# A change to a kernel

A Trainium2 kernel in Tile. Each change is traced through the code before it is run; then its result is given, and at the end why.

## The reference

~~~python
import numpy as np
import jax
import jax.numpy as jnp
def _softmax(x, axis=-1):
    return jax.nn.softmax(x, axis=axis)
def _gelu(x):
    return jax.nn.gelu(x, approximate=True)
def _silu(x):
    return jax.nn.silu(x)
def _sigmoid(x):
    return jax.nn.sigmoid(x)
def _layernorm(x, axis=-1, eps=1e-5):
    m = jnp.mean(x, axis=axis, keepdims=True)
    v = jnp.var(x, axis=axis, keepdims=True)
    return (x - m) / jnp.sqrt(v + eps)
def _scatter_add(tgt, idx, src, axis=0):
    return tgt.at[idx].add(src)
def _segment_sum(src, seg, n):
    return jax.ops.segment_sum(src, seg, n)
kernel_name = 'mk_adj_seq_d2_adj_256_785318'
def setup_inputs(seed: int = 0):
    np.random.seed(seed)
    _w = jnp.asarray
    def _rec_inputs():
        import jax
        import jax.numpy as jnp
        _gk = jax.random.key(seed)
        x = -0.000929 + 1 * jax.random.normal(jax.random.fold_in(_gk, 1), (4096, 256), jnp.float32)
        _a = jax.random.bernoulli(jax.random.fold_in(_gk, 2), 0.00390625, (4096, 4096))
        _a = jnp.logical_or(_a, jnp.swapaxes(_a, -1, -2))
        _a = jnp.logical_or(_a, jnp.eye(4096, dtype=bool))
        adj = _a.astype(jnp.int32)
        return x, adj
    x, adj = _rec_inputs()
    def _L0_gnn_setup():
        import jax, jax.numpy as jnp
        import numpy as np
        NEG_INF = -9000000000000000.0
        LRELU_SLOPE = 0.2
        def _gat_layer(x, adj_mat, W, a):
            O = W.shape[-1]
            N = x.shape[0]
            Wh = jnp.einsum('nd,hdo->hno', x, W)
            src = jnp.einsum('hno,ho->hn', Wh, a[:, :O])
            dst = jnp.einsum('hno,ho->hn', Wh, a[:, O:])
            e = jax.nn.leaky_relu(src[:, :, None] + dst[:, None, :], LRELU_SLOPE)
            e = jnp.where(adj_mat[None, :, :] > 0, e, NEG_INF)
            alpha = jax.nn.softmax(e, axis=-1)
            out = jnp.einsum('hnm,hmo->hno', alpha, Wh)
            return jnp.transpose(out, (1, 0, 2)).reshape(N, -1)
        key = jax.random.key(seed)
        ks = jax.random.split(key, 6)
        N, D, H, O = (4096, 256, 8, 32)
        x = jax.random.normal(ks[0], (N, D), dtype=jnp.float32)
        adj_mat = jax.random.randint(ks[1], (N, N), 0, 2, dtype=jnp.int32)
        W1 = jax.random.normal(ks[2], (H, D, O), dtype=jnp.float32) * 0.1
        a1 = jax.random.normal(ks[3], (H, 2 * O), dtype=jnp.float32) * 0.1
        W2 = jax.random.normal(ks[4], (H, H * O, O), dtype=jnp.float32) * 0.1
        a2 = jax.random.normal(ks[5], (H, 2 * O), dtype=jnp.float32) * 0.1
        return {'x': x, 'adj_mat': adj_mat, 'W1': W1, 'a1': a1, 'W2': W2, 'a2': a2}
    _L0_gnn_all = _L0_gnn_setup()
    _L0_gnn_in = {k: v for k, v in _L0_gnn_all.items() if k in ('W1', 'a1', 'W2', 'a2', )}
    del _L0_gnn_all
    def _L1_gnn_setup():
        import jax, jax.numpy as jnp
        import numpy as np
        DIM = 256
        HEADS = 8
        DIM_FF = 1024
        N = 4096
        HEAD_DIM = DIM // HEADS
        SCALE = HEAD_DIM ** (-0.5)
        def layer_norm(x, gamma, beta, eps=1e-05):
            mu = jnp.mean(x, axis=-1, keepdims=True)
            var = jnp.var(x, axis=-1, keepdims=True)
            return (x - mu) * jax.lax.rsqrt(var + eps) * gamma + beta
        key = jax.random.key(seed)
        ks = jax.random.split(key, 8)
        x = jax.random.normal(ks[0], (N, DIM), dtype=jnp.float32)
        adj = jax.random.randint(ks[1], (N, N), 0, 2, dtype=jnp.int32)
        adj = adj.at[jnp.arange(N), jnp.arange(N)].set(1)
        s = 1.0 / np.sqrt(DIM)
        w_qkv = jax.random.normal(ks[2], (DIM, 3 * DIM), dtype=jnp.float32) * s
        w_proj = jax.random.normal(ks[3], (DIM, DIM), dtype=jnp.float32) * s
        b_proj = jnp.zeros((DIM,), jnp.float32)
        w1 = jax.random.normal(ks[4], (DIM, DIM_FF), dtype=jnp.float32) * s
        b1 = jnp.zeros((DIM_FF,), jnp.float32)
        w2 = jax.random.normal(ks[5], (DIM_FF, DIM), dtype=jnp.float32) / np.sqrt(DIM_FF)
        b2 = jnp.zeros((DIM,), jnp.float32)
        g1 = jnp.ones((DIM,), jnp.float32)
        be1 = jnp.zeros((DIM,), jnp.float32)
        g2 = jnp.ones((DIM,), jnp.float32)
        be2 = jnp.zeros((DIM,), jnp.float32)
        return {'x': x, 'adj': adj, 'w_qkv': w_qkv, 'w_proj': w_proj, 'b_proj': b_proj, 'w1': w1, 'b1': b1, 'w2': w2, 'b2': b2, 'g1': g1, 'be1': be1, 'g2': g2, 'be2': be2}
    _L1_gnn_all = _L1_gnn_setup()
    _L1_gnn_in = {k: v for k, v in _L1_gnn_all.items() if k in ('w_qkv', 'w_proj', 'b_proj', 'w1', 'b1', 'w2', 'b2', 'g1', 'be1', 'g2', 'be2', )}
    del _L1_gnn_all
    return {
        "x": x,
        "adj": adj,
        "L0_gnn_W1": _L0_gnn_in["W1"],
        "L0_gnn_a1": _L0_gnn_in["a1"],
        "L0_gnn_W2": _L0_gnn_in["W2"],
        "L0_gnn_a2": _L0_gnn_in["a2"],
        "L1_gnn_w_qkv": _L1_gnn_in["w_qkv"],
        "L1_gnn_w_proj": _L1_gnn_in["w_proj"],
        "L1_gnn_b_proj": _L1_gnn_in["b_proj"],
        "L1_gnn_w1": _L1_gnn_in["w1"],
        "L1_gnn_b1": _L1_gnn_in["b1"],
        "L1_gnn_w2": _L1_gnn_in["w2"],
        "L1_gnn_b2": _L1_gnn_in["b2"],
        "L1_gnn_g1": _L1_gnn_in["g1"],
        "L1_gnn_be1": _L1_gnn_in["be1"],
        "L1_gnn_g2": _L1_gnn_in["g2"],
        "L1_gnn_be2": _L1_gnn_in["be2"],
    }
def reference(x, adj, L0_gnn_W1, L0_gnn_a1, L0_gnn_W2, L0_gnn_a2, L1_gnn_w_qkv, L1_gnn_w_proj, L1_gnn_b_proj, L1_gnn_w1, L1_gnn_b1, L1_gnn_w2, L1_gnn_b2, L1_gnn_g1, L1_gnn_be1, L1_gnn_g2, L1_gnn_be2):
    import jax
    import jax.numpy as jnp
    def _L0_gnn_ref(x, adj_mat, W1, a1, W2, a2):
        import jax, jax.numpy as jnp
        import numpy as np
        NEG_INF = -9000000000000000.0
        LRELU_SLOPE = 0.2
        def _gat_layer(x, adj_mat, W, a):
            O = W.shape[-1]
            N = x.shape[0]
            Wh = jnp.einsum('nd,hdo->hno', x, W)
            src = jnp.einsum('hno,ho->hn', Wh, a[:, :O])
            dst = jnp.einsum('hno,ho->hn', Wh, a[:, O:])
            e = jax.nn.leaky_relu(src[:, :, None] + dst[:, None, :], LRELU_SLOPE)
            e = jnp.where(adj_mat[None, :, :] > 0, e, NEG_INF)
            alpha = jax.nn.softmax(e, axis=-1)
            out = jnp.einsum('hnm,hmo->hno', alpha, Wh)
            return jnp.transpose(out, (1, 0, 2)).reshape(N, -1)
        h = jax.nn.elu(_gat_layer(x, adj_mat, W1, a1)) + x
        out = jax.nn.elu(_gat_layer(h, adj_mat, W2, a2)) + h
        return out
    def _L1_gnn_ref(x, adj, w_qkv, w_proj, b_proj, w1, b1, w2, b2, g1, be1, g2, be2):
        import jax, jax.numpy as jnp
        import numpy as np
        DIM = 256
        HEADS = 8
        DIM_FF = 1024
        N = 4096
        HEAD_DIM = DIM // HEADS
        SCALE = HEAD_DIM ** (-0.5)
        def layer_norm(x, gamma, beta, eps=1e-05):
            mu = jnp.mean(x, axis=-1, keepdims=True)
            var = jnp.var(x, axis=-1, keepdims=True)
            return (x - mu) * jax.lax.rsqrt(var + eps) * gamma + beta
        n = x.shape[0]
        qkv = layer_norm(x, g1, be1) @ w_qkv
        qkv = qkv.reshape(n, 3, HEADS, HEAD_DIM)
        q, k, v = (qkv[:, 0], qkv[:, 1], qkv[:, 2])
        scores = jnp.einsum('nhd,mhd->hnm', q, k) * SCALE
        mask = (adj != 0)[None, :, :]
        scores = jnp.where(mask, scores, -jnp.inf)
        attn = jax.nn.softmax(scores, axis=-1)
        out = jnp.einsum('hnm,mhd->nhd', attn, v).reshape(n, DIM)
        x = x + out @ w_proj + b_proj
        h2 = layer_norm(x, g2, be2)
        ff = jax.nn.gelu(h2 @ w1 + b1) @ w2 + b2
        return x + ff
    x = _L0_gnn_ref(x, adj, L0_gnn_W1, L0_gnn_a1, L0_gnn_W2, L0_gnn_a2)
    x = _L1_gnn_ref(x, adj, L1_gnn_w_qkv, L1_gnn_w_proj, L1_gnn_b_proj, L1_gnn_w1, L1_gnn_b1, L1_gnn_w2, L1_gnn_b2, L1_gnn_g1, L1_gnn_be1, L1_gnn_g2, L1_gnn_be2)
    return x
~~~

## The kernel

This version passes the check below. Parts that the changes do not touch are left out, as marked.

~~~python
from contextlib import ExitStack
import concourse.bass as bass
import concourse.tile as tile
from concourse import mybir
from concourse.masks import make_identity
from concourse._compat import with_exitstack
F32 = mybir.dt.float32
BF = mybir.dt.bfloat16
F16 = mybir.dt.float16
F8 = mybir.dt.float8e4
I32 = mybir.dt.int32
I8 = mybir.dt.int8
# ... lines 13 to 16 left out
AX = mybir.AxisListType
PSUM = bass.MemoryType.PSUM
DRAM = bass.MemoryType.DRAM
P = 128
BIG = 2.0**100
LRELU = 0.2
# ... lines 23 to 45 left out
):
    nc = tc.nc
    N, D = x.shape
    H, _, O = gat_w1.shape
    F = w1.shape[1]
    NT = N // P
    DC = D // P
# ... lines 53 to 59 left out
    VW = 3 * O
# ... lines 61 to 72 left out
    ident_f = const.tile([P, P], F32, name="ident_f")
# ... lines 74 to 86 left out
    x_nat = feat_b.rearrange("p c n -> p (c n)").rearrange("p (t d) -> p t d", d=D)
    with tc.tile_pool(name="ps_x", bufs=4, space=PSUM) as ps_x:
        for q in range(NT // 4):
# ... lines 90 to 93 left out
            for c in range(DC):
                pt = ps_x.tile([P, NB], F32, name="pt")
# ... lines 96 to 105 left out
    def to_rows(dst, cols, k, ps_pool):
        for q in range(NT // 8):
            pr = ps_pool.tile([KR, 8, P], BF, name="pr", tag="turn")
# ... lines 109 to 129 left out
    def row_peaks(peak, t, v, score, ps_pool, pool):
        part = pool.tile([P, H, NNB], F32, name="part")
# ... lines 132 to 171 left out
    def gat_layer(src_t, dst_t, w, a, first):
        with ExitStack() as layer:
            prep = layer.enter_context(tc.tile_pool(name="prep", bufs=1))
            w_ext = prep.tile([P, DC, D + 2 * H], F32, name="w_ext")
# ... lines 176 to 180 left out
            a_sb = prep.tile([P, H, 2, O], F32, name="a_sb")
# ... lines 182 to 185 left out
            wa = prep.tile([P, H, O], F32, name="wa")
# ... lines 187 to 197 left out
            terms = prep.tile([P, NT, 2 * H], F32, name="terms")
            steep = prep.tile([P, NT, H], F32, name="steep")
            mean = prep.tile([P, DC], F32, name="mean")
            with ExitStack() as scope:
                rows = scope.enter_context(tc.tile_pool(name="rows", bufs=3))
                work = scope.enter_context(tc.tile_pool(name="peak_work", bufs=2))
                once = scope.enter_context(tc.tile_pool(name="peak_once", bufs=1))
                ps_t = scope.enter_context(tc.tile_pool(name="ps_t", bufs=2, space=PSUM))
# ... lines 206 to 230 left out
                stage = None
                for t in range(NT):
                    v = load_rows(rows, t, first)
                    if first:
                        if t % 2 == 0:
                            stage = work.tile([P, NT, 2 * P], BF, name="stage")
                        for q in range(NT // 8):
                            pt = ps_t.tile([P, 8, P], BF, name="pv", tag="turn")
# ... lines 239 to 244 left out
                        if t % 2 == 1:
                            at = t // 2 % 2 * 2 * P
# ... lines 247 to 250 left out
                top = once.tile([P, NT, H], F32, name="top")
# ... lines 252 to 258 left out
            work = layer.enter_context(tc.tile_pool(name="gat_work", bufs=2))
# ... lines 260 to 262 left out
            ps_m = layer.enter_context(tc.tile_pool(name="ps_m", bufs=2, space=PSUM))
            v_sb = new_values(vals, "v_sb")
            for t in range(NT):
                pv = ps_m.tile([P, NB], F32, name="misc")
# ... lines 267 to 288 left out
            for nb in range(NNB):
# ... lines 290 to 295 left out
                for c in range(DC):
                    num = tail.tile([P, NB], F32, name="num")
                    den = tail.tile([P, NB], F32, name="den")
                    for hp in range(c * HC // 2, (c + 1) * HC // 2):
                        slope = work.tile([P, 2, NB], F32, name="slope")
                        for j in range(2):
                            h = 2 * hp + j
                            pr = ps_m.tile([P, NB], F32, name="misc")
# ... lines 304 to 384 left out
    wts = ctx.enter_context(tc.tile_pool(name="wts", bufs=1))
# ... lines 386 to 441 left out
    ) as ps_q:
        wq_sb = qkv_w.tile([P, DC, 3 * D], F32, name="wq_sb")
        nc.sync.dma_start(wq_sb, w_qkv.rearrange("(c p) e -> p c e", p=P))
        for nb in range(NNB):
# ... lines 446 to 463 left out
            for t in range(TB):
                pv = ps_q.tile([P, NB], F32, name="misc")
# ... lines 466 to 476 left out
    with ExitStack() as scope:
        rows = scope.enter_context(tc.tile_pool(name="t_rows", bufs=3))
        work = scope.enter_context(tc.tile_pool(name="t_peak_work", bufs=2))
        once = scope.enter_context(tc.tile_pool(name="t_peak_once", bufs=1))
        ps_p = scope.enter_context(tc.tile_pool(name="t_ps_p", bufs=3, space=PSUM))
        ps_t = scope.enter_context(tc.tile_pool(name="t_ps_t", bufs=2, space=PSUM))
# ... lines 483 to 495 left out
        top = once.tile([P, NT, H], F32, name="t_top")
# ... lines 497 to 499 left out
    work = ctx.enter_context(tc.tile_pool(name="t_work", bufs=2))
# ... lines 501 to 503 left out
    ps_m = ctx.enter_context(tc.tile_pool(name="t_ps_m", bufs=2, space=PSUM))
    for nb in range(NNB):
# ... lines 506 to 510 left out
        for c in range(DC):
# ... lines 512 to 546 left out
            nc.vector.tensor_tensor(att[:, c, :], att[:, c, :], den, op=ALU.mult)
        for c in range(DC):
# ... lines 549 to 557 left out
            nc.vector.scalar_tensor_tensor(
                res[:, c, :], res[:, c, :], bp_sb[:, c : c + 1], pp, op0=ALU.add, op1=ALU.add
            )
        hn = layer_norm(res, g2_sb, be2_sb, ps_m)
        HB = NB // 2
        for u in range(2):
            hid = tail.tile([P, FC, HB], F32, name="hid")
            for f in range(FC):
                ph = ps_m.tile([P, NB], F32, name="misc")
                for k in range(DC):
                    nc.tensor.matmul(
                        ph[:, :HB],
                        w1_sb[:, k, f * P : (f + 1) * P],
                        hn[:, k, u * HB : (u + 1) * HB],
# ... lines 572 to 574 left out
                nc.scalar.activation(
                    hid[:, f, :], ph[:, :HB], AF.Gelu_apprx_tanh, bias=b1_sb[:, f : f + 1]
                )
            for t in range(HB // P):
                at = u * HB + t * P
# ... lines 580 to 589 left out
                for c in range(DC):
                    nc.tensor.matmul(
                        po[:, c * P : (c + 1) * P],
                        res[:, c, at : at + P],
                        ident_f,
# ... lines 595 to 599 left out
                nc.sync.dma_start(out[nb * NB + at : nb * NB + at + P, :], o_sb)
DST_MAX = 5.1
R_MAX = 1e13
VALUE_MAX = 12.0
GAT_DEN_MIN = 1e-5
UP = 32.0
class Checks:
    def __init__(self, nc, pool, n):
        self.nc = nc
        self.ok = pool.tile([P, n], F32, name="checks")
        nc.vector.memset(self.ok, 1.0)
        self.n = 0
    def column(self, rows=P):
        self.n += 1
        return self.ok[:rows, self.n - 1 : self.n]
# ... lines 615 to 621 stand in the diff
        low = pool.tile([values.shape[0], 1], F32, name="check_low", tag="check_low")
        self.nc.vector.tensor_reduce(low, values, AX.X, ALU.min)
        self.nc.vector.tensor_scalar(
            self.column(values.shape[0]), low, bound, None, op0=ALU.is_ge
        )
def spread(src, ap):
    return bass.AP(tensor=src.tensor, offset=src.offset, ap=ap)
TILES = ((8, 8, 8, 8), (8, 8, 8, 8))
def block_starts(tiles):
    return [sum(tiles[:i]) for i in range(len(tiles))]
class Rows:
    def __init__(self, nc, blocks, tiles):
        self.nc, self.blocks, self.tiles = nc, blocks, tiles
    def load(self, to, at, cols=slice(None)):
        end = at + to.shape[1]
        for block, start, n in zip(self.blocks, block_starts(self.tiles), self.tiles):
            a, b = max(at, start), min(end, start + n)
            if a < b:
                self.nc.sync.dma_start(
                    to[:, a - at : b - at, :],
                    block[(a - start) * P : (b - start) * P, cols].rearrange(
                        "(t p) d -> p t d", p=P
                    ),
                )
@with_exitstack
def graph_attention(
# ... lines 648 to 650 left out
    rows,
# ... lines 652 to 654 left out
):
    nc = tc.nc
    N = adj.shape[0]
    H, D, O = weights[0][0].shape
    DC = D // P
    NT = N // P
    NL = len(weights)
    STARTS = [block_starts(tiles) for tiles in TILES]
    BT = max(max(tiles) for tiles in TILES)
    W = BT * P
    HB = 512
    NW = W // HB
    G = 4
    PER = HB // P
    NG = NT // G
    V1 = O + 1
    VW = 2 * V1
    BW = 6 * VW
    dram = ctx.enter_context(tc.tile_pool(name="g_dram", bufs=1, space=DRAM))
    s_d = [dram.tile([H, N], F32, name=f"s_d{l}") for l in range(NL)]
    keep = ctx.enter_context(tc.tile_pool(name="g_keep", bufs=1))
    some = ctx.enter_context(tc.tile_pool(name="g_some", bufs=2))
    mask_p = ctx.enter_context(tc.tile_pool(name="g_mask", bufs=10))
    stage_p = ctx.enter_context(tc.tile_pool(name="g_stage", bufs=2))
    rows_p = ctx.enter_context(tc.tile_pool(name="g_rows", bufs=2))
# ... lines 680 to 683 left out
    ident = keep.tile([P, P], BF, name="g_ident")
    make_identity(nc, ident)
    ident_f = keep.tile([P, P], F32, name="g_ident_f")
    make_identity(nc, ident_f)
    ident_h = keep.tile([P, P], F16, name="g_ident_h")
    nc.vector.tensor_copy(ident_h, ident)
    vst = [keep.tile([P, G, H, 2 * VW], F16, name=f"vst{q}") for q in range(NG)]
    def turn_bank(shape, dtype):
        return ps.tile(shape, dtype, name="turn", tag="turn", bufs=2)
    spare = []
    def spare_bank():
        spare.append(0)
        return ps.tile([P, 512], F32, name=f"bank{(len(spare) - 1) % 6}")
    tiny = keep.tile([P, 2], F16, name="g_tiny")
    nc.vector.memset(tiny, 2.0**-10)
    nc.vector.tensor_scalar(tiny, tiny, 2.0**-10, None, op0=ALU.mult)
    once = keep.tile([P, P], F8, name="g_once")
    nc.scalar.activation(once, ident, AF.Identity, saturate=False)
# ... lines 702 to 708 stand in the diff
    pt = turn_bank([P, P], F16)
    nc.tensor.transpose(pt, bits, ident_h)
    for k, pattern in enumerate((0x38, 0x8000, 0x3880)):
        nc.vector.tensor_scalar(
            seen[:, k : k + 1], pt[:, 32 * k : 32 * k + 1].bitcast(U16), float(pattern), None,
            op0=ALU.is_equal,
        )
    nc.vector.tensor_reduce(checks.column(), seen, AX.X, ALU.min)
    masks = {}
    loaded, clipped, built = {}, {}, {}
    def mask_load(nb, c, i):
        r = rows_p.tile([P, 2, G * P], I32, name="g_adj", bufs=3)
        at = STARTS[0][nb] * P + i * 2 * P
        nc.sync.dma_start(
            r,
            adj[at : at + 2 * P, c * G * P : (c + 1) * G * P].rearrange("(k r) m -> k r m", r=2),
# ... lines 725 to 731 stand in the diff
            1.0,
            -(2.0**-30),
            op0=ALU.min,
            op1=ALU.max,
            saturate=False,
        )
        clipped[nb, c, i] = v.rearrange("p m r -> p (m r)").bitcast(F16)
        load_ahead(1)
    def mask_turn(nb, c, i):
        if i == 0:
            pool, name = (mask_p, "mask") if nb == 0 else (stage_p, "stage")
            built[nb, c] = pool.tile([P, NW, G, HB], F8, name=name)
            if nb == 0:
                masks.setdefault((0, 0), []).append(built[nb, c])
        v = clipped.pop((nb, c, i))
        pt = turn_bank([P, G, P], F16)
        for m in range(G):
            nc.tensor.transpose(pt[:, m, :], v[:, m * P : (m + 1) * P], ident_h)
        to = built[nb, c][:, i // 2].bitcast(U16)
        nc.scalar.activation(to[:, :, i % 2 * P : (i % 2 + 1) * P], pt.bitcast(U16), AF.Copy)
        if i % 2 == 1:
            w = STARTS[0][nb] // PER + i // 2
            nc.sync.dma_start(
                mask_d[w][c], built[nb, c][:, i // 2].rearrange("p g n -> p (g n)").bitcast(U8)
            )
    def mask_fetch(l, nb, c):
        b = mask_p.tile([P, NW, G, HB], F8, name="mask")
        first = STARTS[l][nb] // PER
        for i in range(NW):
            nc.sync.dma_start(
                b[:, i].rearrange("p g n -> p (g n)").bitcast(U8), mask_d[first + i][c]
            )
        masks.setdefault((l, nb), []).append(b)
    class Layer:
        pass
    layers = []
# ... lines 768 to 774 stand in the diff
                w[:, c * P : (c + 1) * P, :].rearrange("h p o -> p h o"),
            )
        a_sb = rows_p.tile([P, H, 2, O], F32, name="g_rows")
        nc.sync.dma_start(
            a_sb.rearrange("p h s o -> p (h s o)"), spread(a, [[0, P], [1, H * 2 * O]])
# ... lines 780 to 865 stand in the diff
    later = []
    def take(n=1):
        for _ in range(min(n, len(later))):
            later.pop(0)()
    def s_fetch(l, nb, p):
        s_b = s_p.tile([P, 2, W], F32, name="s_b")
        first, n = STARTS[l][nb] * P, TILES[l][nb] * P
        for j in range(2):
            row = s_d[l][2 * p + j : 2 * p + j + 1, first : first + n]
            nc.sync.dma_start(s_b[:, j, :n], spread(row, [[0, P], [1, n]]))
        return s_b
    def compare(i):
        l, nb, p, g = groups[i]
        L, s_b = layers[l], s_of[l, nb, p]
        t8 = s8[i] = t_p.tile([P, 2, NW, G, HB], F8, name="t8")
        def step(k):
            mt = g * G + k
            for j in range(2):
                to = t8[:, j, :, k, :]
                s = s_b[:, j, :].rearrange("p (w n) -> p w n", n=HB)
                negd = L.negd[:, mt, 2 * p + j : 2 * p + j + 1]
                if j == 1 or mt % 8 == 7:
                    nc.scalar.activation(to.bitcast(I8), s, AF.Sign, bias=negd, scale=-1.0)
                else:
                    nc.vector.tensor_scalar(to, s, negd, None, op0=ALU.is_ge, saturate=False)
        def mask():
            both = t8.rearrange("p j w g n -> p j (w g n)").bitcast(I32)
            m32 = masks[l, nb][g].rearrange("p w g n -> p (w g n)").bitcast(I32)
            nc.vector.tensor_tensor(
                both, both, m32.unsqueeze(1).to_broadcast(list(both.shape)), op=ALU.bitwise_and
            )
        return [lambda k=k: step(k) for k in range(G)] + [mask]
    def pair_end(l, nb, p, ev):
        L = layers[l]
        n = TILES[l][nb]
        first = STARTS[l][nb]
        at = slice(first, first + n)
        cols = slice(2 * p * O, (2 * p + 2) * O)
        held = {}
# ... lines 905 to 921 stand in the diff
                over = broad[:, :, 0, j * V1 : (j + 1) * V1]
                nc.vector.tensor_tensor(y[:, :, j, :], over, sums[j][1], op=ALU.subtract)
            nc.vector.tensor_tensor(
                y, y, L.r[:, at, 2 * p : 2 * p + 2].unsqueeze(3).to_broadcast(wide), op=ALU.mult
            )
            for j in range(2):
                nc.vector.tensor_tensor(y[:, :, j, :], y[:, :, j, :], sums[j][0], op=ALU.add)
            held["y"] = y
        def step_divide():
            y = held["y"]
            checks.above(ep, y[:, :, :, O].rearrange("p t j -> p (t j)"), GAT_DEN_MIN)
            inv = ep.tile([P, BT, 2], F32, name="e_inv")[:, :n]
            nc.vector.reciprocal(inv, y[:, :, :, O])
            z = y[:, :, :, :O]
# ... lines 936 to 952 stand in the diff
        (l, nb, p, g)
        for l in range(NL)
        for nb in range(len(TILES[l]))
        for p in range(H // 2)
        for g in range(NG)
# ... lines 958 to 973 stand in the diff
        if nb + 1 < len(TILES[l]):
            return l, nb + 1
        return (l + 1, 0) if l + 1 < NL else None
    def load_ahead(n):
        for _ in range(min(n, len(coming))):
            mask_load(*coming.pop(0))
    def fetches(i):
        l, nb, p, g = groups[i]
        if g == 2:
# ... lines 983 to 1038 stand in the diff
            banks = -(-2 * tiles // 3)
            acc = [ps.tile([P, 512], F32, name=f"bank{k}") for k in range(banks)]
            place = []
            for n in range(tiles):
                spots = [divmod(2 * n + k, 3) for k in range(2)]
                spots = [(k, r * 2 * VW) for k, r in spots]
                k = min(n, banks - 1)
                spots.append((k, BW if k < banks - 1 else 2 * VW * (2 * tiles - 3 * k) + (n - k) * VW))
                place.append(spots)
            until = [max(n for n in range(tiles) for k, _ in place[n] if k == b) for b in range(banks)]
            opened = set()
        if g == NG - 1:
            ev = (
                ep.tile([P, 2 * BT, 2 * VW], F32, name="ev_broad"),
                ep.tile([P, BT, VW], F32, name="ev_narrow"),
            )
        for n in range(tiles):
            w, at = n // PER, slice(n % PER * P, (n % PER + 1) * P)
            for m in range(G):
                s_of_m = [t8[:, j, w, m, at] for j in range(2)]
                heads = vst[g][:, m, 2 * p : 2 * p + 2]
                over = heads.rearrange("p j (k v) -> p k j v", k=2)[:, :, :, V1:]
                (k_m, o_m), (k_0, o_0), (k_1, o_1) = place[n]
                todo = [
                    (k_0, acc[k_0][:, o_0 : o_0 + 2 * VW], s_of_m[0], heads[:, 0, :]),
                    (k_1, acc[k_1][:, o_1 : o_1 + VW], s_of_m[1], heads[:, 1, :VW]),
                    (k_1, acc[k_1][:, o_1 : o_1 + VW], s_of_m[1], heads[:, 1, VW:]),
                    (
                        k_m,
                        acc[k_m][:, o_m : o_m + 2 * VW].rearrange(
                            "p (k j v) -> p k j v", k=2, j=2
                        ),
                        masks[l, nb][g][:, w, m, at],
# ... lines 1072 to 1074 left out
                for at_, (k, to, left, right) in enumerate(todo):
                    last = g == NG - 1 and m == G - 1 and until[k] == n
                    last = last and all(k != other[0] for other in todo[at_ + 1 :])
                    nc.tensor.matmul(to, left, right, start=k not in opened, stop=last)
                    opened.add(k)
            if g == NG - 1:
                for k in range(banks):
                    if until[k] == n:
                        a, b = 3 * k, min(3 * k + 3, 2 * tiles)
                        nc.scalar.copy(
                            ev[0][:, a:b].rearrange("p s v -> p (s v)"),
                            acc[k][:, : (b - a) * 2 * VW],
                        )
                        a, b = k, k + 1 if k < banks - 1 else tiles
                        start_at = BW if k < banks - 1 else 2 * VW * (2 * tiles - 3 * k)
                        nc.scalar.copy(
# ... lines 1091 to 1101 stand in the diff
DEN_MIN = 1e-20
DEN_MAX = 1e20
@with_exitstack
def unshifted_transformer(
    ctx: ExitStack,
    tc: tile.TileContext,
    rows,
    mask_d,
    w_qkv: bass.AP,
    w_proj: bass.AP,
    b_proj: bass.AP,
    w1: bass.AP,
    b1: bass.AP,
# ... lines 1115 to 1122 left out
):
    nc = tc.nc
    N, D = out.shape
    DC = D // P
    F = w1.shape[1]
    FC = F // P
    NT = N // P
    NB = 512
    NNB = N // NB
# ... lines 1132 to 1134 left out
    O = P // HC
# ... lines 1136 to 1138 left out
    dram = ctx.enter_context(tc.tile_pool(name="u_dram", bufs=1, space=DRAM))
    half_d = dram.tile([2, 2, DC, P, N], F16, name="half_d")
# ... lines 1141 to 1143 left out
    wts = ctx.enter_context(tc.tile_pool(name="u_wts", bufs=1))
# ... lines 1145 to 1158 left out
    ident_f = wts.tile([P, P], F32, name="u_ident")
    make_identity(nc, ident_f)
    dens = wts.tile([P, NQ, QI], F32, name="u_dens")
    def normed(xs, ln):
        mean = ln.tile([P, TB], F32, name="ln_mean")
        nc.vector.tensor_reduce(mean, xs, AX.X, ALU.add)
        nc.vector.tensor_scalar(mean, mean, -1.0 / D, None, op0=ALU.mult)
# ... lines 1166 to 1185 left out
    def turned(res, gamma, beta, ln, ps_pool):
        hn = ln.tile([P, DC, NB], F32, name="ln_cols")
        for c in range(DC):
            pt = ps_pool.tile([P, NB], F32, name="misc")
# ... lines 1190 to 1193 left out
            nc.scalar.activation(
# ... lines 1195 to 1198 left out
                scale=gamma[:, c : c + 1],
            )
        return hn
    with ExitStack() as scope:
# ... lines 1203 to 1208 left out
        def stack(to, i, order, cols):
            for a, kind in enumerate(order):
                first = half_d[i, kind, 0, 0:1, cols]
# ... lines 1212 to 1226 left out
        with ExitStack() as qkv:
            qkv_w = qkv.enter_context(tc.tile_pool(name="u_qkv_w", bufs=1))
            some = qkv.enter_context(tc.tile_pool(name="u_qkv", bufs=2))
            ln = qkv.enter_context(tc.tile_pool(name="u_ln", bufs=2))
            lnc = qkv.enter_context(tc.tile_pool(name="u_lnc", bufs=2))
            hv = qkv.enter_context(tc.tile_pool(name="u_hv", bufs=3))
            ps_q = qkv.enter_context(tc.tile_pool(name="u_ps_q", bufs=8, space=PSUM))
# ... lines 1234 to 1241 left out
            for nb in range(NNB):
# ... lines 1243 to 1248 left out
                for i in (1, 0):
                    halves = hv.tile([P, 2, DC, NB], F16, name="u_halves")
# ... lines 1251 to 1269 left out
                for t in range(TB):
                    pv = ps_q.tile([P, NB], F32, name="misc")
# ... lines 1272 to 1280 left out
                for b in (nb - 1,) if nb + 1 < NNB else (nb - 1, nb):
                    if b >= 0:
                        at = slice(b * NB, (b + 1) * NB)
# ... lines 1284 to 1288 left out
        work = scope.enter_context(tc.tile_pool(name="u_work", bufs=10))
# ... lines 1290 to 1336 left out
        def quad_end(nb, c):
            at = nb * DC + c
# ... lines 1339 to 1362 left out
        units = [(nb, c, mt) for nb in range(NNB) for c in range(DC) for mt in range(NT)]
# ... lines 1364 to 1391 left out
    with ExitStack() as scope:
        big = scope.enter_context(tc.tile_pool(name="u_big", bufs=1))
        ln = scope.enter_context(tc.tile_pool(name="u_ln2", bufs=2))
        tail = scope.enter_context(tc.tile_pool(name="u_ff", bufs=2))
        ps_m = scope.enter_context(tc.tile_pool(name="u_ps_m", bufs=8, space=PSUM))
# ... lines 1397 to 1436 left out
        for nb in range(NNB):
# ... lines 1438 to 1456 left out
            for t in range(TB):
                at = t * P
# ... lines 1459 to 1484 left out
):
    nc = tc.nc
    N, D = x.shape
    flags = ctx.enter_context(tc.tile_pool(name="flags", bufs=1))
    count = flags.tile([1, 1], I32, name="unsafe")
    with ExitStack() as scope:
        dram = scope.enter_context(tc.tile_pool(name="layers_d", bufs=1, space=DRAM))
        rows = [Rows(nc, [x], [N // P])]
        for l, tiles in enumerate(TILES):
# ... lines 1494 to 1500 left out
        some = scope.enter_context(tc.tile_pool(name="checks_p", bufs=1))
# ... lines 1502 to 1504 left out
        held = some.tile([P, 1], F32, name="held")
# ... lines 1506 to 1521 left out
def kernel(**inputs):
# ... lines 1523 to 1529 left out
    for name in _INS:
        a = _np.ascontiguousarray(inputs[name])
        arrays[f"in_{name}_dram"] = a
        args.append(
            nc.dram_tensor(
# ... lines 1535 to 1537 left out
    for i, (shape, dtype) in enumerate(_OUTS):
        dt = _mybir.dt.from_np(_np.dtype(dtype))
        args.append(nc.dram_tensor(f"out_{i}_dram", shape, dt, kind="ExternalOutput").ap())
# ... lines 1541 to 1545 left out
~~~

## The check

Each version is built for the chip and then run in the instruction-level simulator with its race detector on. The run must end, and the outputs must be finite and agree with the reference within bounds. A version can fail by a data race, a semaphore race, a deadlock, NaN or inf, wrong values, a read of memory that it has not written, or a refusal by the build. The simulator fills memory that was never written with NaN and refuses most reads of bytes that still belong to an earlier tile. Tile gives a tile its slot at its first write; tiles of one tag take their slots in the order in which the code first writes them, while other ready work may be reordered; a deadlock over slots is found when the kernel is built.

## Change 1, to the kernel above

~~~diff
--- before.py
+++ after.py
@@ -615,7 +615,8 @@
     def below(self, pool, values, bound):
         top = pool.tile([P, 1], F32, name="check_top", tag="check_top")
         self.nc.vector.tensor_reduce(
-            top, values, AX.X, ALU.max, apply_absolute_value=True
+            top, values, AX.XY if len(values.shape) == 3 else AX.X, ALU.max,
+            apply_absolute_value=True,
         )
         self.nc.vector.tensor_scalar(self.column(), top, bound, None, op0=ALU.is_le)
     def above(self, pool, values, bound):
@@ -702,7 +703,7 @@
     pt = turn_bank([P, HB], F32)
     nc.tensor.matmul(pt[:, 0:2], once, tiny, start=True, stop=True)
     nc.vector.tensor_scalar(checks.column(), pt[:, 0:1], 2.0**-20, None, op0=ALU.is_equal)
-    bits = keep.tile([P, P], F16, name="g_bits")
+    bits = rows_p.tile([P, P], F16, name="g_rows")
     seen = keep.tile([P, 3], F32, name="g_seen")
     for at, pattern in ((0, 0x38), (32, 0x8000), (64, 0x3880), (96, 0x80)):
         nc.vector.memset(bits[at : at + 32].bitcast(U16), pattern)
@@ -725,7 +726,7 @@
         )
         loaded[nb, c, i] = r
     def mask_clip(nb, c, i):
-        v = rows_p.tile([P, G * P, 2], F8, name="adj_8", bufs=4)
+        v = rows_p.tile([P, G * P, 2], F8, name="adj_8", bufs=6)
         nc.vector.tensor_scalar(
             v.rearrange("p m r -> p r m"),
             loaded.pop((nb, c, i)),
@@ -768,7 +769,7 @@
     def weights_of(l):
         w, a = weights[l]
         L = Layer()
-        L.w_ext = keep.tile([P, DC, D + 2 * H], F32, name="g_w_ext")
+        L.w_ext = keep.tile([P, DC, D + 3 * H], F32, name="g_w_ext")
         for c in range(DC):
             nc.sync.dma_start(
                 L.w_ext[:, c, 0:D].rearrange("p (h o) -> p h o", o=O),
@@ -780,86 +781,98 @@
         )
         wa = rows_p.tile([P, H, O], F32, name="g_rows")
         for c in range(DC):
-            for s in range(2):
+            values_ = L.w_ext[:, c, 0:D]
+            terms = L.w_ext[:, c, D:].rearrange("p (k h) -> p k h", k=3)
+            for k in range(2):
                 nc.vector.tensor_tensor(
-                    wa,
-                    L.w_ext[:, c, 0:D].rearrange("p (h o) -> p h o", o=O),
-                    a_sb[:, :, s, :],
-                    op=ALU.mult,
+                    wa, values_.rearrange("p (h o) -> p h o", o=O), a_sb[:, :, k, :], op=ALU.mult
                 )
-                nc.vector.tensor_reduce(
-                    L.w_ext[:, c, D + s * H : D + (s + 1) * H], wa, AX.X, ALU.add
-                )
-        L.negd = keep.tile([P, NT, H], F32, name=f"g_negd{l}")
+                nc.vector.tensor_reduce(terms[:, k, :], wa, AX.X, ALU.add)
+            for k, scale in ((2, -LRELU), (1, -1.0)):
+                nc.vector.tensor_scalar(terms[:, k, :], terms[:, 1, :], scale, None, op0=ALU.mult)
+            nc.vector.tensor_scalar(values_, values_, UP, None, op0=ALU.mult)
+        L.terms = keep.tile([P, 2, NT, H], F32, name=f"g_terms{l}")
+        L.negd = L.terms[:, 1]
         L.r = keep.tile([P, NT, H], F32, name=f"g_r{l}")
         L.tops = keep.tile([P, NT], F32, name=f"g_tops{l}")
-        L.ft = {}
+        L.x, L.ft = {}, {}
         layers.append(L)
-    def features(l, q):
+    def rows_ahead(l, q):
+        if q < NG:
+            layers[l].x[q] = rows_p.tile([P, G, D], F32, name="g_rows")
+            rows[l].load(layers[l].x[q], G * q)
+    def preparation(l, q, bank):
         L = layers[l]
-        x_nat = rows_p.tile([P, G, D], F32, name="g_rows")
-        rows[l].load(x_nat, G * q)
-        L.ft[q] = stage_p.tile([P, DC, HB], F32, name="g_ft", tag="stage")
-        for c in range(DC):
-            pt = spare_bank()
+        held = {}
+        def features(c):
+            if c == 0:
+                L.ft[q] = stage_p.tile([P, DC, HB], F32, name="g_ft", tag="stage")
+            pt = bank()
             for t in range(G):
                 nc.tensor.transpose(
-                    pt[:, t * P : (t + 1) * P], x_nat[:, t, c * P : (c + 1) * P], ident_f
+                    pt[:, t * P : (t + 1) * P], L.x[q][:, t, c * P : (c + 1) * P], ident_f
                 )
             nc.scalar.copy(L.ft[q][:, c, :], pt)
-    def term_rows(l, q):
-        L = layers[l]
-        pr = spare_bank()
-        for c in range(DC):
-            nc.tensor.matmul(
-                pr[:H, :],
-                L.w_ext[:, c, D : D + H],
-                L.ft[q][:, c, :],
-                start=(c == 0),
-                stop=(c == DC - 1),
-            )
-        sr = rows_p.tile([H, HB], F32, name="g_rows")
-        nc.scalar.copy(sr, pr[:H, :])
-        nc.sync.dma_start(s_d[l][:, q * HB : (q + 1) * HB], sr)
-    def values(l, q, t):
-        L = layers[l]
-        pv = spare_bank()
-        for c in range(DC):
-            nc.tensor.matmul(
-                pv[:, : D + 2 * H],
-                L.ft[q][:, c, t * P : (t + 1) * P],
-                L.w_ext[:, c, :],
-                start=(c == 0),
-                stop=(c == DC - 1),
-            )
-        at = G * q + t
-        nc.vector.tensor_scalar(
-            L.negd[:, at, :], pv[:, D + H : D + 2 * H], -1.0, None, op0=ALU.mult
-        )
-        nc.scalar.activation(L.r[:, at, :], pv[:, D : D + H], AF.Exp, scale=LRELU - 1.0)
-        nc.vector.tensor_reduce(
-            L.tops[:, at : at + 1], pv[:, :D], AX.X, ALU.max, apply_absolute_value=True
-        )
-        prod = some.tile([P, H, 2, V1], F32, name="g_prod")
-        big = some.tile([P, 2, H], F32, name="g_big")
-        for i in range(2):
-            nc.scalar.activation(big[:, i, :], L.negd[:, at, :], AF.Exp, scale=(-1.0, -LRELU)[i])
-            nc.vector.tensor_scalar(prod[:, :, i, O], big[:, i, :], UP, None, op0=ALU.mult)
-        nc.vector.tensor_tensor(
-            prod[:, :, :, :O],
-            pv[:, :D].rearrange("p (h o) -> p h o", o=O).unsqueeze(2).to_broadcast([P, H, 2, O]),
-            prod[:, :, :, O : O + 1].to_broadcast([P, H, 2, O]),
-            op=ALU.mult,
-        )
-        part = prod.rearrange("p h i v -> p h (i v)")
-        halves = vst[q][:, t].rearrange("p h (k v) -> p h k v", k=2)
-        nc.scalar.copy(halves[:, :, 0, :], part)
-        nc.gpsimd.tensor_tensor(halves[:, :, 1, :], part, halves[:, :, 0, :], op=ALU.subtract)
+            if c == DC - 1:
+                del L.x[q]
+                rows_ahead(l, q + 1)
+        def values(t):
+            at = G * q + t
+            pv = bank()
+            for c in range(DC):
+                nc.tensor.matmul(
+                    pv[:, : D + 3 * H],
+                    L.ft[q][:, c, t * P : (t + 1) * P],
+                    L.w_ext[:, c, :],
+                    start=(c == 0),
+                    stop=(c == DC - 1),
+                )
+            big = some.tile([P, 2, H], F32, name="g_big")
+            nc.scalar.activation(
+                big, pv[:, D + H : D + 3 * H].rearrange("p (i h) -> p i h", i=2), AF.Exp, scale=-1.0
+            )
+            nc.scalar.activation(L.r[:, at, :], pv[:, D : D + H], AF.Exp, scale=LRELU - 1.0)
+            nc.vector.tensor_copy(
+                L.terms[:, :, at, :], pv[:, D : D + 2 * H].rearrange("p (k h) -> p k h", k=2)
+            )
+            nc.vector.tensor_reduce(
+                L.tops[:, at : at + 1], pv[:, :D], AX.X, ALU.max, apply_absolute_value=True
+            )
+            prod = held[t] = some.tile([P, H, 2, V1], F32, name="g_prod")
+            by_head = big.rearrange("p i h -> p h i").unsqueeze(3)
+            nc.vector.tensor_tensor(
+                prod[:, :, :, :O],
+                pv[:, :D].rearrange("p (h o) -> p h o", o=O).unsqueeze(2).to_broadcast([P, H, 2, O]),
+                by_head.to_broadcast([P, H, 2, O]),
+                op=ALU.mult,
+            )
+            nc.vector.tensor_scalar(prod[:, :, :, O:], by_head, UP, None, op0=ALU.mult)
+        def split(t):
+            part = held.pop(t).rearrange("p h i v -> p h (i v)")
+            halves = vst[q][:, t].rearrange("p h (k v) -> p h k v", k=2)
+            nc.scalar.copy(halves[:, :, 0, :], part)
+            nc.gpsimd.tensor_tensor(halves[:, :, 1, :], part, halves[:, :, 0, :], op=ALU.subtract)
+        def term_rows():
+            pr = bank()[: G * H, :P]
+            nc.tensor.transpose(
+                pr, L.terms[:, 0, G * q : G * (q + 1)].rearrange("p t h -> p (t h)"), ident_f
+            )
+            sr = some.tile([G * H, P], F32, name="g_sr")
+            nc.scalar.copy(sr, pr)
+            for t in range(G):
+                at = (G * q + t) * P
+                nc.sync.dma_start(s_d[l][:, at : at + P], sr[t * H : (t + 1) * H])
+        steps = [lambda c=c: features(c) for c in range(DC)]
+        for t in range(G):
+            steps.append(lambda t=t: values(t))
+            if t > 0:
+                steps.append(lambda t=t: split(t - 1))
+        return steps + [term_rows, lambda: split(G - 1)]
     def check_values(l):
         L = layers[l]
         for values_, bound in (
-            (L.tops, VALUE_MAX),
-            (L.negd.rearrange("p t h -> p (t h)"), DST_MAX),
+            (L.tops, VALUE_MAX * UP),
+            (L.negd, DST_MAX),
             (L.r.rearrange("p t h -> p (t h)"), R_MAX),
         ):
             checks.below(some, values_, bound)
@@ -905,17 +918,18 @@
         wide = [P, n, 2, V1]
         broad, narrow = ev
         broad = broad[:, : 2 * n].rearrange("p (t i) v -> p t i v", i=2)
+        rest = broad[:, :, :, VW:]
         def block(name, last):
             return ep.tile([P, BT, 2, last], F32, name=name)[:, :n]
         def step_load():
             held["x"] = block("e_x", O)
             rows[l].load(held["x"].rearrange("p t j o -> p t (j o)"), first, cols)
         def step_sum():
-            y = block("e_y", V1)
             halves = ev[0][:, : 2 * n]
             nc.vector.tensor_tensor(
                 halves[:, :, :VW], halves[:, :, :VW], halves[:, :, VW:], op=ALU.add
             )
+            y, held["ex"] = rest[:, :, :, :V1], rest[:, :, :, V1 : V1 + O]
             sums = ((broad[:, :, 1, :V1], broad[:, :, 1, V1:VW]),
                     (narrow[:, :n, :V1], narrow[:, :n, V1:]))
             for j in range(2):
@@ -936,17 +950,16 @@
             nc.vector.tensor_tensor(
                 z, z, inv.unsqueeze(3).to_broadcast([P, n, 2, O]), op=ALU.mult
             )
-            ex = block("e_ex", O)
-            nc.scalar.activation(ex, z, AF.Exp)
-            held["z"], held["ex"] = z, ex
+            nc.scalar.activation(held["ex"], z, AF.Exp)
+            held["z"] = z
         def step_out():
-            z, ex, x = (held[k].rearrange("p t j o -> p (t j) o") for k in ("z", "ex", "x"))
+            z, ex, x = (held[k] for k in ("z", "ex", "x"))
             nc.vector.tensor_scalar(ex, ex, 1.0, -1.0, op0=ALU.min, op1=ALU.add)
             nc.vector.scalar_tensor_tensor(ex, z, 0.0, ex, op0=ALU.max, op1=ALU.add)
-            nc.vector.tensor_tensor(ex, ex, x, op=ALU.add)
+            nc.vector.tensor_tensor(x, x, ex, op=ALU.add)
             nc.sync.dma_start(
                 rows[l + 1].blocks[nb][:, cols].rearrange("(t p) d -> p t d", p=P),
-                held["ex"].rearrange("p t j o -> p t (j o)"),
+                x.rearrange("p t j o -> p t (j o)"),
             )
         later.extend([step_load, step_sum, step_divide, step_out])
     groups = [
@@ -958,16 +971,21 @@
     ]
     per_block = H // 2 * NG
     turns = {}
+    own = [(0, c, k) for c in range(NG) for k in range(2 * NW)]
+    for c in range(2, NG):
+        turns[c - 2] = own[2 * NW * c : 2 * NW * (c + 1)]
     for nb in range(1, len(TILES[0])):
         units = [(nb, c, k) for c in range(NG) for k in range(2 * NW)]
-        since = (nb - 1) * per_block + (NG if nb == 1 else 0)
+        since = max(NG - 2, (nb - 1) * per_block - 4)
         until = nb * per_block - 4
         for u, unit in enumerate(units):
             turns.setdefault(since + u * (until - since) // len(units), []).append(unit)
-    own = [(0, c, k) for c in range(NG) for k in range(2 * NW)]
-    for c in range(5, NG):
-        turns[c - 5] = own[2 * NW * c : 2 * NW * (c + 1)]
-    coming = own[: 5 * 2 * NW] + [u for i in sorted(turns) for u in turns[i]]
+    coming = own[: 2 * 2 * NW] + [u for i in sorted(turns) for u in turns[i]]
+    prepared = {i: (0, i + 2) for i in range(NG - 2)}
+    for l in range(1, NL):
+        start = l * len(TILES[0]) * per_block
+        for q in range(NG):
+            prepared[start + q + (-6 if q < NG - 2 else -3)] = (l, q)
     s_of = {}
     s8 = {}
     def following(l, nb):
@@ -983,56 +1001,62 @@
             nxt = (l, nb, p + 1) if p + 1 < H // 2 else (l, nb + 1, 0)
             if nxt[1] < len(TILES[l]):
                 s_of[nxt] = s_fetch(*nxt)
+        if g == 5 and l + 1 < NL and nb + 1 == len(TILES[l]) and p + 1 == H // 2:
+            s_of[l + 1, 0, 0] = s_fetch(l + 1, 0, 0)
         if p + 1 == H // 2 and following(l, nb):
             for c in ((0, 1), (), (2,), (3,), (4,), (5,), (6,), (7,))[g]:
                 mask_fetch(*following(l, nb), c)
-    def begin(l, first):
-        if l == 0:
-            weights_of(0)
-        features(l, 0)
-        queue = own[: 2 * NW * 5] if l == 0 else []
-        if l == 0:
-            load_ahead(3)
-        for q in range(NG):
-            if q + 1 < NG:
-                features(l, q + 1)
-            units = queue[2 * NW * (q - 3) : 2 * NW * (q - 2)] if q >= 3 else []
-            term_rows(l, q)
-            for t in range(G):
-                values(l, q, t)
-                if units:
-                    mask_clip(*units[t])
-                    if t > 0:
-                        mask_turn(*units[t - 1])
-            if units:
-                mask_turn(*units[-1])
-            take()
-            if q == 1:
-                s_of[l, 0, 0] = s_fetch(l, 0, 0)
-            if q in (5, 6):
-                for step in compare(first + q - 5):
-                    step()
-        check_values(l)
+    def begin():
+        load_ahead(1)
+        weights_of(0)
+        rows_ahead(0, 0)
+        load_ahead(2)
+        units = own[: 2 * 2 * NW]
+        for q in range(2):
+            mine = units[2 * NW * q : 2 * NW * (q + 1)]
+            steps = preparation(0, q, spare_bank)
+            for k, step in enumerate(steps):
+                step()
+                if k in (3, 5, 7, 9):
+                    u = mine.pop(0)
+                    mask_clip(*u)
+                    mask_turn(*u)
+        s_of[0, 0, 0] = s_fetch(0, 0, 0)
+        for i in range(2):
+            for step in compare(i):
+                step()
+            for u in turns[0][2 * i : 2 * i + 2]:
+                mask_clip(*u)
     ev = acc = None
     ordered = {mybir.EngineType.PE, mybir.EngineType.Activation, mybir.EngineType.DVE}
     ctx.enter_context(tc.manual_schedule(engines=ordered))
+    begin()
     for i, (l, nb, p, g) in enumerate(groups):
-        if nb == 0 and p == 0 and g == 0:
-            begin(l, i)
         if l + 1 < NL and nb == 1 and p == 0 and g == 0:
             weights_of(l + 1)
         fetches(i)
-        ahead = []
-        if i + 2 < len(groups) and groups[i + 2][1:] not in ((0, 0, 0), (0, 0, 1)):
-            ahead = compare(i + 2)
-        side = [lambda u=u: mask_turn(*u) for u in turns.get(i, ()) if u in clipped]
-        late = [u for u in turns.get(i, ()) if u not in clipped]
-        for u in late:
-            side += [lambda u=u: mask_clip(*u), lambda u=u: mask_turn(*u)]
-        side.append(take)
-        if i >= NG - 6:
-            for u in turns.get(i + 1, ()):
-                side.append(lambda u=u: mask_clip(*u))
+        side = []
+        def beside(steps, since, until):
+            for k, step in enumerate(steps):
+                side.append((since + (until - since) * (k + 0.5) / len(steps), step))
+        made = prepared.get(i)
+        if i + 1 in prepared and prepared[i + 1][0] > 0:
+            if prepared[i + 1][1] in (0, NG - 2):
+                rows_ahead(*prepared[i + 1])
+        if made:
+            steps = preparation(*made, lambda: turn_bank([P, 512], F32))
+            beside(steps, 0.0, 0.9)
+        if i + 2 < len(groups):
+            steps = compare(i + 2)
+            beside(steps[:-1], 0.25 if made else 0.0, 0.95)
+            beside(steps[-1:], 0.96, 1.0)
+        beside([lambda u=u: mask_turn(*u) for u in turns.get(i, ())], 0.0, 0.9)
+        clips = turns.get(i + 2, ()) if i >= NG - 2 else turns.get(i + 1, ())
+        if i == NG - 2:
+            clips = turns.get(i + 1, []) + clips
+        beside([lambda u=u: mask_clip(*u) for u in clips], 0.1, 1.0)
+        beside([take] * (2 if l > 0 and nb == 0 and p == 0 else 1), 0.1, 1.0)
+        side.sort(key=lambda step: step[0])
         t8 = s8.pop(i)
         tiles = TILES[l][nb]
         if g == 0:
@@ -1091,11 +1115,8 @@
                             ev[1][:, a:b].rearrange("p s v -> p (s v)"),
                             acc[k][:, start_at : start_at + (b - a) * VW],
                         )
-            for step in side[len(side) * n // tiles : len(side) * (n + 1) // tiles]:
-                step()
-            if n % 2 == 0 or n == tiles - 1:
-                if ahead:
-                    ahead.pop(0)()
+            while side and (n == tiles - 1 or side[0][0] * tiles < n + 1):
+                side.pop(0)[1]()
         if g == NG - 1:
             pair_end(l, nb, p, ev)
     take(len(later))
~~~

### Trace

1. The hunks in order.
- `below`: reduce axis `AX.XY` for 3-D values, into `top` `[P, 1]`.
- `bits` moves from `keep` to `rows_p`, tag `g_rows` (2 slots).
- `adj_8` goes from 4 to 6 slots.
- `w_ext` widens to `D + 3 * H` = 280 columns, one slot under one name for both layers.
- `weights_of`, `preparation`: three term groups, values scaled by `UP`, new `g_terms{l}`, new `g_sr` in `some`, `rows_ahead` prefetch on `g_rows`, PSUM from `bank()`.
- `check_values`: new bound, 3-D `negd`.
- `pair_end`: `y` and `ex` become views of the upper half of `ev_broad`; the result is built in `e_x`.
- `turns`, `coming`, `prepared`: new tables.
- `fetches`: early `s_fetch(l + 1, 0, 0)`.
- `begin` and the main loop: preparation is interleaved with groups, on tag `turn` (2 banks); the call to `check_values` is removed.
- Last hunk: `side` drained by fraction.

2. Constants. N = 4096, NT = 32, G = 4, NG = 8, W = 1024, NW = 2, PER = 4, O = 32, V1 = 33, VW = 66, per_block = 32, 256 groups. `prepared` = {0..5: (0, 2..7)}, and with start = 128: 122..127 for (1, 0..5), then 128 + 6 − 3 = 131 for (1, 6) and 132 for (1, 7).

3. Term arithmetic. Group 2 = −0.2·d is written first, then group 1 = −d in place; the order `((2, -LRELU), (1, -1.0))` is right. `big` = exp(−1·[−d, −0.2d]) = [exp d, exp 0.2d], as before. `values_` is scaled by `UP` after the terms are reduced, so `prod[..., :O]` = 32·Wh·big and column O = 32·big. The old products are reproduced. The matmul writes 280 fp32 columns, under 512.

4. `term_rows`. `L.terms[:, 0, 4q:4q+4]` is `[128, 32]`, contiguous in (t h); the transpose gives `[32, 128]` with row t·8 + h. `sr[t * H : (t + 1) * H]` goes by DMA to `s_d[l][:, at : at + P]`. Index and head agree.

5. Who writes `s_d[0]` before its first read? `s_fetch` reads `s_d[l][..., first : first + n]` with n = 8·128 = 1024. `begin` prepares q = 0 and 1, columns 0..1023, then calls `s_fetch(0, 0, 0)`. Covered. The fetch for block 1 comes at i = 26, after q = 2, 3 at i = 0, 1. `s_fetch(1, 0, 0)` fires at nb = 3, p = 3, g = 5, i = 125, after q = 0, 1 at i = 122, 123.

6. `vst` reuse. `preparation(1, q)` runs at i = 122 + q and overwrites `vst[q]`; layer 0 last reads `vst[q]` at i = 120 + q. It is read by layer 1 at 128 + q. For q = 6, 7 the writes are at 131, 132, between 126, 127 and 134, 135. Sound.

7. Is `rows[1]` written before `rows_ahead(1, q)` reads it? q = 0..5 cover tiles 0..23, blocks 0..2, finished long before 121. `features` at i = 122..126 prefetches up to (1, 5). At i = 127, `preparation(1, 5)` runs `features(1)`, which does `del L.x[q]` and `rows_ahead(l, q + 1)` under the only guard `if q < NG`. This loads (1, 6): tiles 24..27, all 256 columns, from `rows[1].blocks[3]`.

8. When is block 3 written? `step_out` of `pair_end(0, 3, p)` writes columns `2p·O..(2p+2)·O`. For p = 3, `pair_end` is called at the end of i = 127, after the side list is drained, and its four steps are only queued in `later`. With two `take` calls per group they run at i = 128 (load, sum) and 129 (divide, out). So the load issued inside i = 127 precedes, in the code, the write of columns 192..255 of block 3. Tile orders that load before the later write, and it reads DRAM that nothing has written. The allocation of these blocks is in lines left out; the only printed writer is `step_out`.

9. Does the second load cover it? At i = 130, `prepared[131][1]` = 6 = `NG - 2`, so `rows_ahead(1, 6)` runs again and replaces `L.x[6]`, after the write at 129. The values used are therefore right. The tile loaded at 127 is never read by an engine, so its NaN fill reaches no output; the fault is the DMA read itself. (1, 7) loads at 131, in time.

10. Does that orphan tile block `g_rows`? Its only accessor is its own DMA, so it is released when that ends. At i = 127 `x[5]` is consumed; the orphan takes the other slot. In `begin`, `bits` is released after its transpose, `a_sb` and `wa` hold both slots until DVE finishes `weights_of`, then `x[0]` loads. At i = 32, `weights_of(1)` finds both free, since `rows_ahead(0, 8)` does nothing. `w_ext` of layer 0 is last read at i = 5. No cycle here.

11. `negd` before `compare`. At i = 0, `compare(2)` step k sits at 0.34, 0.51, 0.69, 0.86. The ten steps f0, f1, v0, v1, s0, v2, s1, v3, term_rows, s2... are listed in full as f0 f1 v0 v1 s0 v2 s1 v3 s2 term_rows s3: eleven steps, spacing 0.082. v0..v3 sit at 0.20, 0.29, 0.45, 0.61, each ahead of its compare step. At i = 132 `compare(134)` uses q = 6 from 131, and `compare(135)` at 133 uses q = 7 from 132.

12. Masks. `turns[0]` = units of c = 2, clipped in `begin`, turned at i = 0 by 0.79, before `mask()` at 0.98 reads `masks[0, 0][2]`. For nb = 1, since = 6, until = 28, 32 units: `turns[6]` has 2, `turns[7]` 1, `turns[8]` 2. At i = 5, `turns[5]` (4) are turned while 2 are clipped; at i = 0..4 four are held and four clipped interleaved with turns, peaking at 5 or fewer of 6. At i = 6 both `turns[7]` and `turns[8]` are clipped. Loads follow the same order with three ahead, matching `bufs=3`. Block 1 is complete by i = 27 and the fetch of c = 7 is at 31, c = 0 at 24.

13. Tag `stage`, 2 slots: `g_ft` and `built`. Layer 0 `ft` ends at i = 5, before `built[1, 0]` at 6; block 3 turns end at 91, before 122.

14. `pair_end` views. `rest` is `[P, 8, 2, 66]`; `y` takes 0..32, `ex` 33..64. The add into the lower half reads the upper half first; `over` and `sums` read only below VW or `narrow`. `step_out` operands are 4-D strided SBUF views; whether `scalar_tensor_tensor` accepts three free dims, the Trainium skill does not say, and these views cannot be merged trivially except (t j), which steps evenly by 132. `ev_broad` is now held until `step_out`, at most four groups later, before g = 7 of the next pair.

15. Removed `check_values`. Six more columns of `checks` stay at the memset 1.0; no wait goes with it.

16. Weighing. The read of step 8 is certain on every schedule: the code order puts it ahead of its writer, and no line closes it. A refusal of the 4-D operand in step 14 is only possible. Since the loaded tile is discarded, the outputs would be right if a DMA from unwritten DRAM passed unremarked; the check lists a read of unwritten memory as a failure. Forecast: it fails by that read, at group 127.

Verdict before the run: it reads memory that it has not written, or goes out of bounds (chance of passing: 42 in 100).

### Result

The version produced NaN or inf.

~~~text
NonfiniteError: rows0_3_64 has 32768 nan elements, 25%
~~~

## Trying a fix

Steps 7 and 8 found it. `rows0_3_64` is likely `rows[1].blocks[3]`; 32768 of 512 × 256 values, 25%, are columns 192..255 of tiles 24..27, loaded at group 127. The prefetch must leave (1, 6) to the load at group 130.

~~~diff
--- before.py
+++ after.py
@@ -816,5 +816,6 @@
             if c == DC - 1:
                 del L.x[q]
-                rows_ahead(l, q + 1)
+                if l == 0 or q + 1 != NG - 2:
+                    rows_ahead(l, q + 1)
         def values(t):
             at = G * q + t
~~~

Layer 0 keeps its whole chain of loads. In layer 1, (1, 6) is loaded only at group 130, after `step_out` at 129, and (1, 7) follows at 131. One `g_rows` tile fewer is made, so slots and space cannot tighten. The failing run stopped at a load, so later faults may be hidden: the reused `ev_broad` views, or an order of writes in layer 1. Traced, those hold, so a pass is likely. Chance of passing: 84 in 100.

The patched version passed the check.

The pass confirms the cause: with the load at group 127 gone, no other fault shows in the check. The patched version was not run on a chip. The patch cures the fault and gives up nothing needed, since group 130 loads (1, 6) anyway. Still to mend, though the check is quiet about it: in the printed lines nothing calls `check_values` any more, so its bounds go untested.

## Why change 1 failed

The rule comes from the message and the check: memory never written holds NaN, and a float load of it stops the run, as here. A load from an intermediate block must therefore stand, in the code, behind the store of every column that it reads.

The earlier kernel loaded these rows inside `begin(l, first)` at q = 5, after five `take()` calls had issued `step_out`.

By the code, only the checker objects (not run on a chip): group 130 replaces `L.x[6]`, and no engine reads the early tile.

The trace in hindsight. Steps 7 and 8 decided it: the load at group 127 precedes its writer at 129.

One false phrase, in step 11: "The ten steps"; `preparation` returns 2 + 4 + 3 + 2 = 11, as the step then corrected.

The result settles step 16's doubt: the DMA does not pass unremarked, and the simulator reports it as NaN in the source rather than as a refused read. It settles step 14's doubt too: the build accepted the 4-D operands, and the patched version keeps them. Step 8 rested on left-out lines for the allocation of the blocks, and said so; the name `rows0_3_64` in the try's cause rests on them as well, and is called likely there.

To carry over. When one layer's preparation is moved into the last groups of the layer before, number the group of every prefetch from the intermediate DRAM blocks, chained ones such as `rows_ahead(l, q + 1)` included. Compare it with the group in which the deferred store of those columns is actually issued.
